# A change to a kernel

A Trainium2 kernel in raw Bass. Each change is traced through the code before it is run; then its result is given, and at the end why.

## The inputs

The reference program's inputs, by name, type and shape:

~~~text
x: float32 [1, 512, 1024]
ctx_2048: float32 [1, 8192, 1024]
mask_BxSxS2_ff0: float32 [1, 512, 8192]
L0_xattn_Wq: float32 [1024, 1024]
L0_xattn_bq: float32 [1024]
L0_xattn_Wk: float32 [1024, 1024]
L0_xattn_bk: float32 [1024]
L0_xattn_Wv: float32 [1024, 1024]
L0_xattn_bv: float32 [1024]
L0_attn_Wq: float32 [1024, 1024]
L0_attn_Wk: float32 [1024, 256]
L0_attn_Wv: float32 [1024, 256]
L0_attn_Wproj: float32 [1024, 1024]
L0_attn_q_gain: float32 [16]
L0_attn_q_A: float32 [1024, 16]
L0_attn_q_B: float32 [16, 1024]
L0_attn_k_A: float32 [1024, 16]
L0_attn_k_B: float32 [16, 256]
L0_attn_v_A: float32 [1024, 16]
L0_attn_v_B: float32 [16, 256]
L0_attn_p_A: float32 [1024, 16]
L0_attn_p_B: float32 [16, 1024]
L0_ffn_router_weight: float32 [16, 1024]
L0_ffn_e_bias: float32 [16]
L0_ffn_w_up: float32 [16, 1024, 512]
L0_ffn_w_down: float32 [16, 512, 1024]
L0_ffn_shared_up: float32 [1024, 2048]
L0_ffn_shared_down: float32 [2048, 1024]
~~~

## The kernel

This version passes the check below. Parts that the changes do not touch are left out, as marked.

~~~python
from contextlib import ExitStack
import numpy as np
import concourse.bass as bass
from concourse import mybir
F32 = mybir.dt.float32
F32R = mybir.dt.float32r
I32 = mybir.dt.int32
ALU = mybir.AluOpType
ACT = mybir.ActivationFunctionType
AX = mybir.AxisListType
P = 128
T = 512
D = 1024
TB = T // P
DB = D // P
W = 512
# ... lines 17 to 25 left out
class Memory:
    def __init__(self, nc, stack):
        self.nc, self.stack = nc, stack
    def sb(self, name, shape, dt=F32, stack=None):
        return (stack or self.stack).enter_context(self.nc.sbuf_tensor(name, shape, dt))
    def psum(self, name, shape, dt=F32, stack=None):
        return (stack or self.stack).enter_context(self.nc.psum_tensor(name, shape, dt))
    def sem(self, name):
        return self.stack.enter_context(self.nc.semaphore(name))
def make_identity(pool, ident, done):
    pool.memset(ident[:, :], 0.0).then_inc(done, 1)
    pool.wait_ge(done, 1)
    pool.affine_select(out=ident[:, :], in_=ident[:, :], compare_op=ALU.not_equal, fill=1.0,
                       base=0, pattern=[[-1, P]], channel_multiplier=1).then_inc(done, 1)
class LayerNorm:
    def __init__(self, m):
        self.bn_done = m.sem("ln_bn_done")
        self.aggr_done = m.sem("ln_aggr_done")
        self.eps_done = m.sem("ln_eps_done")
        self.rstd_done = m.sem("ln_rstd_done")
        self.xn_done = m.sem("ln_xn_done")
    def half_stats(self, dve, x, stats, tb, h):
        dve.bn_stats(stats[:, tb, h, :], x[:, tb, h * W:(h + 1) * W]).then_inc(self.bn_done, 1)
    def aggregate(self, dve, turn, stats, mean_var, tb):
        dve.wait_ge(self.bn_done, 2 * (TB * turn + tb) + 2)
        dve.bn_aggr(mean_var[:, tb, :], stats[:, tb, :, :]).then_inc(self.aggr_done, 1)
    def stats(self, dve, turn, x, stats, mean_var, tb):
        for h in range(2):
            self.half_stats(dve, x, stats, tb, h)
        self.aggregate(dve, turn, stats, mean_var, tb)
    def rstd(self, pool, turn, mean_var, rstd, consts, tb):
        n = TB * turn + tb
        pool.wait_ge(self.aggr_done, n + 1)
        pool.tensor_tensor(rstd[:, tb:tb + 1], mean_var[:, tb, 1:2], consts[:, 0:1],
                           ALU.add).then_inc(self.eps_done, 1)
        pool.wait_ge(self.eps_done, n + 1)
        pool.tensor_tensor(rstd[:, tb:tb + 1], rstd[:, tb:tb + 1], consts[:, 1:2],
                           ALU.pow).then_inc(self.rstd_done, 1)
    def norm(self, dve, turn, x, xn, mean_var, rstd, tb):
        dve.wait_ge(self.rstd_done, TB * turn + tb + 1)
        dve.tensor_scalar(xn[:, tb, :], x[:, tb, :], mean_var[:, tb, 0:1],
                          rstd[:, tb:tb + 1], ALU.subtract, ALU.mult).then_inc(self.xn_done, 1)
def cross_projections(nc, m, ins, resid, QT, K, V, raw, at, kv_loaded, ident, ln, weff, weff_stored):
    QT_hi, QT_lo = QT
    K_hi, K_lo = K
    V_hi, V_lo = V
    SCALE = 1.0 / float(np.sqrt(D))
    GROUPS = 6
    HALVES = 2 * GROUPS
    x_loaded = [m.sem(f"a_x_loaded{t}") for t in range(TB)]
    bias_loaded = m.sem("a_bias_loaded")
    w_loaded = [m.sem(f"a_w_loaded{h}") for h in range(2)]
    w_first = m.sem("a_w_first")
    ident_done = m.sem("a_ident_done")
    consts_done = m.sem("a_consts_done")
    xt_ready, xt_hi_done, xt_lo_done = m.sem("a_xt_ready"), m.sem("a_xt_hi"), m.sem("a_xt_lo")
    w_hi_done, w_split, w_used = m.sem("a_w_hi"), m.sem("a_w_split"), m.sem("a_w_used")
    out_ready, biased, out_hi, out_lo = (m.sem("a_out_ready"), m.sem("a_biased"),
                                         m.sem("a_out_hi"), m.sem("a_out_lo"))
    block_loaded, low_ready, low_done = m.sem("a_block_loaded"), m.sem("a_low_ready"), m.sem("a_low_done")
    LOW_SPLIT = 3
    with ExitStack() as stage:
        sb = lambda *a: m.sb(*a, stack=stage)
        stats = sb("a_stats", [P, TB, 2, 6])
        mean_var = sb("a_mean_var", [P, TB, 2])
        rstd = sb("a_rstd", [P, TB])
        consts = sb("a_consts", [P, 2])
        b_cols = sb("a_b_cols", [P, 2 * DB])
        bv_rows = at("a_bv_rows", [P, D], F32, "s_sb")
        tmp = at("a_tmp", [P, 2, W], F32, "s_sb", 4096)
        stack_mask = sb("a_stack_mask", [P, 2])
        p_raw, p_hi = at("a_p_raw", [P, 2, D], F32, "K_hi"), at("a_p_hi", [P, 2, D], F32R, "K_hi", 8192)
        p_s = at("a_p_s", [P, 2, D], F32R, "PT")
        w_block = at("a_w_block", [P, 4, W], F32, "K_lo", 8192)
        bank = m.psum("a_banks", [P, 8, W], stack=stage)
        xT_hi = V_hi[:, 1, :, :].rearrange("p b n -> p (b n)").rearrange("p (e t) -> p e t", t=T)
        xT_lo = V_lo[:, 1, :, :].rearrange("p b n -> p (b n)").rearrange("p (e t) -> p e t", t=T)
        def w_buf(t, w):
            return t[:, 1, 4 * (w % 2):4 * (w % 2) + 4, :]
        def out_tile(o, hi):
            g, i = divmod(o, 4)
            if g < 2:
                return (V_hi if hi else V_lo)[:, 0, i, g * W:(g + 1) * W]
            if g < 4:
                return (QT_hi if hi else QT_lo)[:, 4 * (g - 2) + i, :]
            return (K_hi if hi else K_lo)[:, 0, 4 * (g - 4) + i, :]
        def w_feature(x, w, j):
            return x[:, w % 2, j * W:(j + 1) * W]
        with nc.Block() as block:
            @block.sync
            def _(sp):
                def load_x(t):
                    sp.dma_start(resid[:, t, :], ins["x"][t]).then_inc(x_loaded[t], 16)
                def load_half(h):
                    sp.dma_start(raw[:, 0, h * D:(h + 1) * D],
                                 ins["xattn_w"][0][:, h * D:(h + 1) * D]).then_inc(w_first if h == 0 else w_loaded[0], 16)
                load_x(0)
                load_x(1)
                load_half(0)
                load_x(2)
                load_half(1)
                load_x(3)
                for w in range(1, HALVES):
                    if w >= 2:
                        sp.wait_ge(w_split, w + 2)
                    sp.dma_start(raw[:, w % 2, :], ins["xattn_w"][w]).then_inc(w_loaded[w % 2], 16)
                for n in range(2):
                    sp.wait_ge(w_split, HALVES + 2 + n)
                    sp.dma_start(raw[:, n, :], ins["kv"][n]).then_inc(kv_loaded[n], 16)
            @block.gpsimd
            def _(pool):
                pool.memset(consts[:, 0:1], LN_EPS).then_inc(consts_done, 1)
                pool.memset(consts[:, 1:2], -0.5).then_inc(consts_done, 1)
                make_identity(pool, ident, ident_done)
                pool.wait_ge(consts_done, 2)
                def first_weights_lo(j):
                    pool.wait_ge(w_hi_done, j + 1)
                    pool.tensor_tensor(w_buf(K_lo, 0)[:, j, :], w_feature(raw, 0, j), f32(w_buf(K_hi, 0)[:, j, :]),
                                       ALU.subtract).then_inc(w_split, 1)
                ln.rstd(pool, 0, mean_var, rstd, consts, 0)
                ln.rstd(pool, 0, mean_var, rstd, consts, 1)
                first_weights_lo(0)
                first_weights_lo(1)
                ln.rstd(pool, 0, mean_var, rstd, consts, 2)
                first_weights_lo(2)
                first_weights_lo(3)
                ln.rstd(pool, 0, mean_var, rstd, consts, 3)
                pool.dma_start(b_cols[:, :], ins["xattn_b_cols"]).then_inc(bias_loaded, 16)
                pool.dma_start(bv_rows[:, :], ins["xattn_bv"].to_broadcast([P, D])).then_inc(bias_loaded, 16)
                pool.dma_start(stack_mask[:, :], ins["stack_mask"][:, 2:4]).then_inc(bias_loaded, 16)
                pool.dma_start(p_raw[0:3 * RANK, :, :], ins["attn_p"]).then_inc(bias_loaded, 16)
                for n in range(4):
                    if n:
                        pool.wait_ge(weff_stored, 16 * n)
                    pool.dma_start(w_block[:, :, :], ins["attn_w"][6 + n].rearrange("p (b n) -> p b n", n=W)
                                   ).then_inc(block_loaded, 16)
                    pool.wait_ge(low_done, LOW_SPLIT + 4 * n + 4)
                    pool.dma_start(weff[n].rearrange("p (b n) -> p b n", n=W), w_block[:, :, :]).then_inc(weff_stored, 16)
            @block.tensor
            def _(pe):
                pe.wait_ge(ident_done, 2)
                def turn_x(t):
                    pe.wait_ge(ln.xn_done, t + 1)
                    for h in range(2):
# ... lines 170 to 172 left out
                        for i in range(4):
                            e = 4 * h + i
                            mm = pe.transpose(bank[:, 6 + n % 2, i * P:(i + 1) * P],
                                              resid[:, t, e * P:(e + 1) * P], ident[:, :])
# ... lines 177 to 221 left out
            @block.scalar
            def _(act):
                def weights_hi(w):
# ... lines 225 to 230 left out
                    act.activation(w_buf(K_hi, w), raw[:, w % 2, :].rearrange("p (e n) -> p e n", n=W),
                                   ACT.Copy).then_inc(w_hi_done, 1)
                def first_weights_hi(j):
                    act.wait_ge(w_first if j < 2 else w_loaded[0], 16)
                    act.activation(w_buf(K_hi, 0)[:, j, :], w_feature(raw, 0, j), ACT.Copy).then_inc(w_hi_done, 1)
# ... lines 236 to 257 left out
            @block.vector
            def _(dve):
                def weights_lo(w):
# ... lines 261 to 263 left out
                    dve.tensor_tensor(w_buf(K_lo, w), raw[:, w % 2, :].rearrange("p (e n) -> p e n", n=W),
                                      f32(w_buf(K_hi, w)), ALU.subtract).then_inc(w_split, 1)
                def x_stats(t):
                    dve.wait_ge(x_loaded[t], 16)
                    ln.stats(dve, 0, resid, stats, mean_var, t)
# ... lines 269 to 276 left out
                ln.norm(dve, 0, resid, resid, mean_var, rstd, 0)
                ln.norm(dve, 0, resid, resid, mean_var, rstd, 1)
# ... lines 279 to 282 left out
                ln.norm(dve, 0, resid, resid, mean_var, rstd, 2)
# ... lines 284 to 286 left out
                ln.norm(dve, 0, resid, resid, mean_var, rstd, 3)
# ... lines 288 to 292 left out
                for g in range(GROUPS):
# ... lines 294 to 300 left out
                    if g == 5:
                        dve.wait_ge(weff_stored, 64)
# ... lines 303 to 321 left out
                    if 2 * g + 3 < HALVES:
                        weights_lo(2 * g + 3)
                    if g == 0:
                        dve.tensor_copy(p_hi[0:3 * RANK, :, :], p_raw[0:3 * RANK, :, :]).then_inc(low_done, 1)
                        dve.wait_ge(low_done, 1)
                        for k in range(2):
                            dve.scalar_tensor_tensor(p_s[0:3 * RANK, k, :], f32(p_hi[0:3 * RANK, k, :]),
                                                     stack_mask[0:3 * RANK, k:k + 1], p_raw[0:3 * RANK, k, :],
                                                     ALU.mult, ALU.add).then_inc(low_done, 1)
H, HKV, HD = 16, 4, 64
GROUP = H // HKV
RANK = 16
RMS_EPS = float(np.finfo(np.float32).eps)
MASKED = -1e30
PAIRS = H // 2
UNITS = TB * PAIRS
PIECES = 3 * TB
CHUNKS = 16
STEPS = TB * CHUNKS
SPLITS = STEPS - TB
BODY = 2 * TB
Y_BANK, FILL_BANK = 4, 5
MINC = 10
MAXC = (2 * T - 16) // P + 16
ORDER = ((0, 0), (0, 1), (0, 2), (0, 3), (1, 0), (2, 0), (1, 1), (2, 1), (1, 2), (1, 3), (2, 2), (2, 3))
AHEAD = 7
FILLED = PIECES - AHEAD
TAKEN = [3 * i + 3 for i in range(FILLED)]
PIECE_SLOTS = {5: 5, 6: 9, 7: 13, 8: 19, 9: 25, 10: 31, 11: 37}
ROWS_SLOTS = {8: 28, 9: 30, 10: 40, 11: 42, 12: 55, 13: 57}
FILL_PARTS = (((0, 1), (2,)), ((3, 4), (5,)), ((6,), (7,)))
def route_rows(pe, out, F, first, last):
    for e in range(DB):
        w, rows = F["rw_pair"][:, e, :], slice(first, last)
# ... lines 356 to 362 stand in the diff
    PT_hi, PT_lo = PT
    names = """masked rowmax newmax stats_ready exp_done pt_ready pt_hi pt_lo pv_ready acc_done sum_done
        kv_hi kv_split recip zeros_done y_cleared scores_ready""".split()
    b = {n: m.sem("b_" + n) for n in names}
    mask_loaded = [m.sem(f"b_mask_loaded{i}") for i in range(4)]
    names = """tab_loaded consts_done causal_done ab_loaded table_hi table_split
        xt_ready xt_hi xt_lo w_hi w_split group_done lr_ready lr_hi lr_lo
        out_ready piece_copied piece_out ms_done rms_done gained normed cos_done sin_done
        rotated qk_ready qk_read v_step vss vnorm vn_done
        s_ready s_masked s_max s_exp pt_ready pt_act pt_dve y_ready recip_done y_done
        yv dot along y_out add_done""".split()
    s = {n: m.sem("c_" + n) for n in names}
    with ExitStack() as stage:
        sb = lambda *a: m.sb(*a, stack=stage)
        neg_rowmax = sb("b_neg_rowmax", [P, 2])
        neg_max = sb("b_neg_max", [P, 2, TB])
        change = sb("b_change", [P, TB])
        alpha = sb("b_alpha", [P, TB])
        rowsum = sb("b_rowsum", [P, TB])
        total = sb("b_total", [P, TB])
        stats, mean_var = sb("c_stats", [P, TB, 2, 6]), sb("c_mean_var", [P, TB, 2])
        rstd, consts = sb("c_rstd", [P, TB]), sb("c_consts", [P, 3])
        cos, sin = sb("c_cos", [P, TB, HD // 2]), sb("c_sin", [P, TB, HD // 2])
        gain, causal = sb("c_gain", [P, H]), sb("c_causal", [P, P])
        stack_mask = sb("c_stack_mask", [P, 5])
        vss, ms = sb("c_vss", [P, TB * HKV]), sb("c_ms", [P, 3, 8])
        s_neg_max, s_rowsum, recip = sb("c_neg_max", [P, 2, 2]), sb("c_rowsum", [P, 2, 2]), sb("c_recip", [P, 4, 2])
        dots = sb("c_dots", [P, 2, GROUP])
        bank = F["bank"]
        S_ps, T_ps = bank[:, 0:2, :], bank[:, 2:4, :]
        zeros = at("c_zeros", [P, D], F32, "lr")
        lr_s, lr_lo = at("c_lr_s", [P, T], F32R, "lr"), at("c_lr_lo", [P, T], F32R, "lr", 2048)
        qT, y = at("c_qT", [P, PAIRS, T], F32, "QT_hi"), at("c_y", [P, TB, D], F32, "QT_lo")
# ... lines 396 to 403 left out
        key_piece, piece = at("c_key_piece", [P, TB, W], F32, "s_sb"), at("c_piece", [P, 3, W], F32, "V_lo1")
        sq, cosp = at("c_sq", [P, 2, W], F32, "V_lo1", 6144), at("c_cosp", [P, 2, W], F32, "V_lo1", 10240)
        along = at("c_along", [P, 2, GROUP * HD], F32, "V_lo1", 14336)
        p_sb, pT_sb = at("c_probs", [P, 2, 2, W], F32, "s_sb"), at("c_PT", [P, 2, 2, W], F32, "PT")
        v_sq = at("c_v_sq", [P, TB * HKV * HD], F32, "PT")
# ... lines 409 to 419 left out
        def raw_tile(u):
            n = W if u % TB < 2 else D
            return raw[:, u % 2, :].rearrange("p (b n) -> p b n", n=n)
        def x_row(t):
            return raw[:, t // 2, (t % 2) * D:(t % 2 + 1) * D]
        def raw_loaded(eng, i, turn):
            eng.wait_ge(kv_loaded[i], 16 * (SPLITS // 2 + turn + 1))
        def w_piece(x, w):
            return x[:, (w // 2) % 2, 4 * (w % 2):4 * (w % 2) + 4, :]
        def w_raw(w):
            return raw[:, w % 2, :].rearrange("p (e n) -> p e n", n=W)
# ... lines 431 to 444 left out
            return ORDER[i][1]
        def last_of(t):
            return ORDER.index((2, t))
        def piece_row(i):
            return key_piece[:, i, :] if i < TB else piece[:, (i - TB) % 3, :]
        def by_heads(row, i):
            return row[:, 0:heads(i) * HD].rearrange("p (h d) -> p h d", d=HD)
        def half(row, i, k):
            return by_heads(row, i)[:, :, k * 32:(k + 1) * 32]
        def piece_bank(i):
            return bank[:, (2, 3, 4, 5, 7, 6, 4)[i] if i < AHEAD else FILL_BANK, :]
        def turn_bank(i):
            return bank[:, i % 2 if i < 5 else Y_BANK, :]
        def keys_of(u):
            return (u // PAIRS + 1) * P
        def s_banks(u):
            return bank[:, 2:4, :] if u % 2 == 0 else bank[:, 6:8, :]
        def slot_read(eng, k):
            for j, at_slot in PIECE_SLOTS.items():
                if at_slot == k:
                    eng.wait_ge(s["qk_read"], j + 1)
                    return True
            for n, at_slot in ROWS_SLOTS.items():
                if at_slot == k:
                    eng.wait_ge(s["xt_lo"], n + 1)
                    return True
            return False
        def passes(engine, step, after):
            for u in range(BODY):
                step(0, u, u)
            with engine.Fori(1, STEPS // BODY - 1) as it:
                for u in range(BODY):
                    step(it * BODY, u, BODY)
            last = STEPS - BODY
# ... lines 479 to 485 stand in the diff
                    sp.wait_ge(b["kv_split"], base + (u - 1))
                    sp.dma_start(raw[:, u % 2, :], ins["kv"][base + u]).then_inc(kv_loaded[u % 2], 16)
                with sp.Fori(1, SPLITS // 2) as it:
                    for u in range(2):
                        load(it * 2, u)
                def load_weights(w):
                    if w == 6:
                        sp.wait_ge(weff_stored, 64)
                    sp.dma_start(raw[:, w % 2, :], ins["attn_w"][w] if w < 6 else weff[w - 6]
                                 ).then_inc(kv_loaded[w % 2], 16)
                sp.wait_ge(b["kv_split"], SPLITS)
                load_weights(0)
                load_weights(1)
                for i in range(2):
                    sp.wait_ge(s["w_split"], i + 1)
                    sp.dma_start(raw[:, i, :].rearrange("p (t d) -> p t d", d=D),
                                 ins["x"][2 * i:2 * i + 2].rearrange("t p d -> p t d")).then_inc(kv_loaded[i], 16)
                sp.wait_ge(b["scores_ready"], STEPS)
                sp.dma_start(A_raw[:, :, :], ins["attn_A"]).then_inc(s["ab_loaded"], 16)
                sp.dma_start(B_raw[:, :, :], ins["attn_B"]).then_inc(s["ab_loaded"], 16)
                sp.wait_ge(s["xt_ready"], TB)
                load_weights(2)
                sp.wait_ge(s["xt_ready"], 2 * TB)
                load_weights(3)
                for w in range(4, 10):
                    sp.wait_ge(s["w_split"], w - 1)
                    load_weights(w)
                sp.wait_ge(s["qk_ready"], PIECES)
                for i in range(2):
                    sp.dma_start(F["s_raw"][:, i, :], ins["shared_w"][i]).then_inc(d[f"s_loaded{i}"], 16)
            @block.gpsimd
            def _(pool):
                for u in range(4):
                    pool.dma_start(s_sb[:, u, :], ins["mask"][u]).then_inc(mask_loaded[u], 16)
                pool.memset(zeros[:, :], 0.0).then_inc(b["zeros_done"], 1)
                pool.dma_start(cos[:, :, :], ins["cos"]).then_inc(s["tab_loaded"], 16)
                pool.dma_start(sin[:, :, :], ins["sin"]).then_inc(s["tab_loaded"], 16)
                pool.dma_start(gain[:, :], ins["gain"].to_broadcast([P, H])).then_inc(s["tab_loaded"], 16)
                pool.dma_start(stack_mask[:, :], ins["stack_mask"]).then_inc(s["tab_loaded"], 16)
# ... lines 525 to 530 left out
                with pool.Fori(1, STEPS // 4) as it:
                    for u in range(4):
                        pool.wait_ge(b["pt_ready"], it * 4 + (u - 3))
                        pool.dma_start(s_sb[:, u, :], ins["mask"][it * 4 + u]).then_inc(mask_loaded[u], 16)
                pool.wait_ge(s["consts_done"], 3)
                for t in range(TB):
                    ln.rstd(pool, 1, mean_var, rstd, consts, t)
# ... lines 538 to 573 left out
                def tables():
                    pool.wait_ge(s["piece_out"], PIECES)
                    pool.wait_ge(s["qk_ready"], PIECES)
                    for dst, src in ((F["rw"], ins["router_w"]), (F["tok_id"][:, :], ins["tok_id"]),
                                     (F["iota"], ins["iota"].to_broadcast([P, P])),
                                     (F["rank"][:, :], ins["rank"].to_broadcast([P, E])),
                                     (F["e_bias"][:, :], ins["e_bias"].to_broadcast([P, E]))):
# ... lines 581 to 598 left out
                for st in range(3, UNITS + 4):
# ... lines 600 to 609 left out
                    if st == 24:
                        ln.rstd(pool, 2, mean_var, rstd, consts, 0)
                    if st == 30:
                        ln.rstd(pool, 2, mean_var, rstd, consts, 1)
                        pool.wait_ge(s["xt_ready"], 4 * TB - 2)
                        pool.memset(f32(F["rw_pair"]), 0.0).then_inc(d["consts_done"], 1)
                ln.rstd(pool, 2, mean_var, rstd, consts, 2)
                ln.rstd(pool, 2, mean_var, rstd, consts, 3)
            @block.tensor
            def _(pe):
# ... lines 620 to 631 left out
                def transpose(base, u, known):
# ... lines 633 to 635 left out
                    for k in range(4):
                        mm = pe.transpose(T_ps[:, u % 2, k * P:(k + 1) * P],
                                          s_sb[:, u % 4, k * P:(k + 1) * P], ident[:, :])
# ... lines 639 to 661 left out
                def turn_x(t):
                    for h in range(2):
                        n = 2 * t + h
                        pe.wait_ge(ln.xn_done, TB + t + 1)
# ... lines 666 to 669 left out
                        for i in range(4):
                            e = 4 * h + i
                            mm = pe.transpose(xt_bank(n)[:, i * P:(i + 1) * P], x_row(t)[:, e * P:(e + 1) * P],
                                              ident[:, :])
# ... lines 674 to 707 left out
                def turn_piece(i):
# ... lines 709 to 713 left out
                    for k in range(4):
                        mm = pe.transpose(turn_bank(i)[:, k * P:(k + 1) * P],
                                          piece_row(i)[:, k * P:(k + 1) * P], ident[:, :])
# ... lines 717 to 757 left out
                def heads_transpose(u):
# ... lines 759 to 764 left out
                    for h in range(2):
                        for k in range(keys_of(u) // P):
                            mm = pe.transpose(bank[:, h, k * P:(k + 1) * P],
                                              p_sb[:, u % 2, h, k * P:(k + 1) * P], ident[:, :])
# ... lines 769 to 785 left out
                def turn_y(n):
                    t, h = divmod(n - 2 * TB, 2)
                    pe.wait_ge(s["y_out"], HKV * (t + 1))
                    for i in range(4):
                        e = 4 * h + i
                        mm = pe.transpose(xt_bank(n)[:, i * P:(i + 1) * P], y[:, t, e * P:(e + 1) * P], ident[:, :])
# ... lines 792 to 844 left out
                def turn_xn(t):
                    pe.wait_ge(ln.xn_done, 2 * TB + t + 1)
                    for h in range(2):
# ... lines 848 to 850 left out
                        for i in range(4):
                            e = 4 * h + i
                            mm = pe.transpose(xn_bank(n)[:, i * P:(i + 1) * P], F["xn"][:, t, e * P:(e + 1) * P],
                                              ident[:, :])
# ... lines 855 to 867 left out
            @block.scalar
            def _(act):
                act.wait_ge(b["zeros_done"], 1)
                act.dma_start(y_dram[MINC * P:, :].rearrange("(c p) d -> p c d", p=P),
# ... lines 872 to 885 left out
                def step(base, u, known):
# ... lines 887 to 892 left out
                    act.activation(s_sb[:, u % 4, :], s_sb[:, u % 4, :], ACT.Exp,
                                   bias=neg_max[:, (u // TB) % 2, qb:qb + 1],
                                   accum_out=rowsum[:, qb:qb + 1]).then_inc(b["exp_done"], 1)
                    if known < SPLITS:
                        act.wait_ge(kv_loaded[u % 2], base * 8 + 16 * (u // 2 + 1))
# ... lines 898 to 1026 left out
            @block.vector
            def _(dve):
# ... lines 1029 to 1032 left out
                def accumulate(base, u, known):
                    qb = u % TB
                    dve.wait_ge(b["pv_ready"], base + (u + 1))
                    if known < TB:
                        op = dve.tensor_copy(resid[:, qb, :], O_ps(u))
                    else:
                        op = dve.scalar_tensor_tensor(resid[:, qb, :], resid[:, qb, :], alpha[:, qb:qb + 1],
# ... lines 1040 to 1056 left out
                def add_x(t):
# ... lines 1058 to 1062 left out
                    dve.scalar_tensor_tensor(resid[:, t, :], resid[:, t, :], total[:, t:t + 1], x_row(t),
                                             ALU.mult, ALU.add).then_inc(b["recip"], 1)
                    dve.wait_ge(b["recip"], 2 * t + 2)
                    ln.stats(dve, 1, resid, stats, mean_var, t)
                def normalize(t):
                    dve.wait_ge(ln.rstd_done, TB + t + 1)
                    dve.tensor_scalar(x_row(t), resid[:, t, :], mean_var[:, t, 0:1], rstd[:, t:t + 1],
                                      ALU.subtract, ALU.mult).then_inc(ln.xn_done, 1)
                def step(base, u, known):
# ... lines 1072 to 1075 left out
                    dve.tensor_tensor(s_sb[:, u % 4, :], S_ps[:, u % 2, :], s_sb[:, u % 4, :],
                                      ALU.add).then_inc(b["masked"], 1)
                    dve.wait_ge(b["masked"], base + (u + 1))
                    if known < TB:
                        dve.tensor_reduce(now, s_sb[:, u % 4, :], AX.X, ALU.max,
                                          negate=True).then_inc(b["stats_ready"], 1)
                    else:
                        dve.tensor_reduce(neg_rowmax[:, u % 2:u % 2 + 1], s_sb[:, u % 4, :], AX.X, ALU.max,
# ... lines 1084 to 1198 left out
                def add_out(o):
                    t, c = divmod(o, 2)
                    dve.wait_ge(s["out_ready"], PIECES + o + 1)
                    dve.tensor_tensor(resid[:, t, c * W:(c + 1) * W], resid[:, t, c * W:(c + 1) * W],
                                      out_bank(o), ALU.add).then_inc(s["add_done"], 1)
                def half_stats(t, h):
                    dve.wait_ge(s["add_done"], 2 * t + h + 1)
                    ln.half_stats(dve, resid, stats, t, h)
                    if h:
                        ln.aggregate(dve, 2, stats, mean_var, t)
                def third_norm(t):
                    if t == 0:
                        dve.wait_ge(s["w_split"], 10)
                    ln.norm(dve, 2, resid, F["xn"], mean_var, rstd, t)
# ... lines 1213 to 1321 left out
F = 2048
# ... lines 1323 to 1336 left out
def ups_before(n):
    g, i = divmod(n, UNITS_A_GROUP)
    return UP_UNITS * g + min(i, UP_UNITS)
def downs_before(n):
    return n - ups_before(n)
def ffn_semaphores(m):
    names = """s_loaded0 s_loaded1 s_hi s_split unit_ready unit_relu unit_square unit_hi unit_lo unit_added
        tab_loaded consts_done xt_ready xt_hi_done xt_lo_done rw_hi_done rw_split logits_ready lg_read
        scored exp_done route mask_done pos_ready ab_done tok_ready meta_done xn_stored
        e_loaded0 e_loaded1 e_loaded2 e_loaded3 e_hi e_split e_used sp_waited
        idx_done idx_seen gathered tx_ready tx_hi tx_lo relu_done a_done ta_ready ta_hi ta_lo y_done y_stored
        rows_read add_done out_stored""".split()
    return {n: m.sem("d_" + n) for n in names}
def ffn_tiles(m, at, stage):
    F = {"xT_hi": at("d_xT_hi", [P, DB, T], F32R, "QT_hi"), "xT_lo": at("d_xT_lo", [P, DB, T], F32R, "s_sb"),
         "aT_hi": at("d_aT_hi", [P, 4, T], F32R, "V_hi"), "aT_lo": at("d_aT_lo", [P, 4, T], F32R, "V_hi", 8192),
         "a_first": at("d_a_first", [P, 4, T], F32, "V_hi", 8192),
         "s_hi": at("d_s_hi", [P, SHARED_RING, D], F32R, "K_hi", 16384),
         "s_lo": at("d_s_lo", [P, SHARED_RING, D], F32R, "K_lo", 16384),
         "s_raw": at("d_s_raw", [P, 2, D], F32, "V_lo1"),
         "e_hi": at("e_hi", [P, EXPERT_RING, D], F32R, "QT_lo"),
         "e_lo": at("e_lo", [P, EXPERT_RING, D], F32R, "V_hi1"),
         "e_raw": at("e_raw", [P, EXPERT_RAW, D], F32, "raw"),
         "a_e": at("e_a", [P, W], F32, "V_lo1", 8192), "r_e": at("e_relu", [P, W], F32, "V_lo1", 10240),
         "r_u": at("d_relu", [P, W], F32, "V_lo1", 12288), "a_u": at("d_square", [P, W], F32, "V_lo1", 14336),
         "xg": at("e_xg", [P, D], F32, "lr"), "y_sb": at("e_y", [P, D], F32, "V_lo"),
         "xgT_hi": at("e_xgT_hi", [P, DB, P], F32R, "V_lo", 4096),
         "xgT_lo": at("e_xgT_lo", [P, DB, P], F32R, "V_lo", 8192),
         "eaT_hi": at("e_aT_hi", [P, MI // P, P], F32R, "V_lo", 12288),
         "eaT_lo": at("e_aT_lo", [P, MI // P, P], F32R, "V_lo", 14336),
         "rank": m.sb("d_rank", [P, E], stack=stage), "tok_id": m.sb("d_tok_id", [P, TB], stack=stage),
         "e_bias": m.sb("d_e_bias", [P, E], stack=stage), "zero16": m.sb("d_zero16", [P, E], stack=stage)}
    F["xn"] = F["e_raw"]
    F["rw_pair"] = F["e_hi"][:, 2, :].rearrange("p (e n) -> p e n", n=P)
# ... lines 1371 to 1377 stand in the diff
        xT_hi, xT_lo, aT_hi, aT_lo = F["xT_hi"], F["xT_lo"], F["aT_hi"], F["aT_lo"]
        s_hi, s_lo, s_raw = F["s_hi"], F["s_lo"], F["s_raw"]
        e_hi, e_lo, e_raw = F["e_hi"], F["e_lo"], F["e_raw"]
        r_u, a_u, r_e, a_e = F["r_u"], F["a_u"], F["r_e"], F["a_e"]
        xg, y_sb = F["xg"], F["y_sb"]
        idx = sb("e_idx", [P, 1], I32)
        xgT_hi, xgT_lo, eaT_hi, eaT_lo = F["xgT_hi"], F["xgT_lo"], F["eaT_hi"], F["eaT_lo"]
        rank, tok_id, e_bias, zero16 = F["rank"], F["tok_id"], F["e_bias"], F["zero16"]
        slots_i, weights = sb("slots_i", [P, TOPK, TB], I32), sb("weights", [P, TOPK, TB])
        tokens_i, meta = sb("tokens_i", [P, NC, 1], I32), sb("meta", [P, NC + 2, 1], I32)
        small = lambda n: sb(n, [P, TB, EG])
        gmax, gscore, gleft, gkey, gpick, gmask = (small("d_gmax"), small("d_gscore"), small("d_gleft"),
                                                   small("d_gkey"), small("d_gpick"), small("d_gmask"))
        lg_lo = sb("d_lg_lo", [P, TB, E])
        top, wsum = sb("d_top", [P, TB]), sb("d_wsum", [P, TB])
        chunks, chunk_end = sb("d_chunks", [P, E]), sb("d_chunk_end", [P, E])
        first_slot = sb("d_first_slot", [P, E])
        kt = lambda n: sb(n, [P, TOPK, TB])
        pos, slot, chunk, lane = kt("d_pos"), kt("d_slot"), kt("d_chunk"), kt("d_lane")
        is_chunk = sb("d_is_chunk", [P, TOPK * TB, NC])
        expert = sb("d_expert", [P, NC])
        xn, rw_pair, ones, below, iota = F["xn"], F["rw_pair"], F["ones"], F["below"], F["iota"]
        score, biased, left, key, mask, pick0, pick1 = (
            r_e[:, i * TB * E:(i + 1) * TB * E].rearrange("p (t e) -> p t e", e=E) for i in range(7))
        pick = [pick0, pick1]
        lT = xg[:, 0:T]
        ended = xg[:, T + DB * E:T + DB * E + NC * E].rearrange("p (c e) -> p c e", e=E)
        is_lane = y_sb[:, :].rearrange("p (i n) -> p i n", n=P)
        rows = [e_raw[:, i, :] for i in range(4)] + [s_raw[:, i, :] for i in range(2)] + [xg[:, :], y_sb[:, :]]
        bank = F["bank"]
        H_BANK, A_BANK, X_BANK, Y_BANK, LOGIT_BANK = 2, 3, 4, 6, 4
        lgt = bank[:, 7, :].rearrange("p (t n) -> p t n", n=P)
        before = bank[:, 6, 0:TB * E].rearrange("p (t e) -> p t e", e=E)
        count = bank[:, 6, 128:144]
        tok_ps = bank[:, 6, 256:256 + NC]
        blocks = lambda ap: ap.rearrange("p (e t) -> p e t", t=P)
        wide = lambda ap: ap.rearrange("p (e n) -> p e n", n=W)
        def shared_place(i):
            if 4 <= i < 12:
                return e_hi[:, i - 4, :], e_lo[:, i - 4, :]
            if i >= 28:
                return e_hi[:, i - 28, :], e_lo[:, i - 28, :]
            return s_hi[:, i % SHARED_RING, :], s_lo[:, i % SHARED_RING, :]
        def shared_piece_free(eng, i, before_last=None):
            if i == 6:
                eng.wait_ge(s["logits_ready"], 1)
            elif 12 <= i < 16:
                eng.wait_ge(s["unit_ready"], i - 11)
            elif 16 <= i < 20:
                eng.wait_ge(s["unit_ready"], 24)
            elif 20 <= i < 24:
                eng.wait_ge(s["unit_ready"], 24 + i - 19)
            elif 24 <= i < 28:
                eng.wait_ge(s["unit_ready"], 36)
            elif i >= 28:
                eng.wait_ge(s["e_used"], before_last * 8 + 12)
        def shared_split(eng, i):
            eng.wait_ge(s["s_split"], i + 1)
        def unit_bank(n):
            return bank[:, n % 4 if n < 12 or n >= 42 else n % 2, :]
        def unit_bank_free(eng, n):
            if n >= 4 and n not in (42, 43):
                b = n - 4 if n < 14 or n >= 44 else n - 2
                if is_up(b):
                    eng.wait_ge(s["unit_relu"], ups_before(b + 1))
                else:
                    eng.wait_ge(s["unit_added"], downs_before(b + 1))
        def last_chunk(eng):
            eng.wait_ge(s["meta_done"], 1)
# ... lines 1447 to 1453 stand in the diff
                    if i >= 2:
                        shared_split(sp, i - 2)
                    sp.dma_start(s_raw[:, i % 2, :], ins["shared_w"][i]).then_inc(s[f"s_loaded{i % 2}"], 16)
                def load_expert(k, j, what, e):
                    if not isinstance(k, int) or k >= EXPERT_RAW:
                        sp.wait_ge(s["e_split"], k - EXPERT_RAW + 1)
                        sp.sem_inc(s["sp_waited"], 1)
                    src = ins["w_up"][e][:, 2 * j:2 * j + 2, :] if what == "up" else ins["w_down"][e][:, j, :]
                    dst = wide(e_raw[:, j, :]) if what == "up" else e_raw[:, j, :]
                    sp.dma_start(dst, src).then_inc(s[f"e_loaded{j}"], 16)
                def expert_of(c):
                    return sp.value_load(meta[0:1, c, 0:1], min_val=0, max_val=E - 1)
                def load_chunk_up(c, k):
                    e = expert_of(c)
                    for j in range(4):
                        load_expert(k + j, j, "up", e)
                def load_chunk_down(c, k):
                    e = expert_of(c)
                    for j in range(4):
                        load_expert(k + j, j, "down", e)
                load_shared(2)
                load_shared(3)
                sp.wait_ge(ln.xn_done, 3 * TB)
                sp.dma_start(xn_dram.rearrange("(t p) d -> p t d", p=P), xn[:, :, :]).then_inc(s["xn_stored"], 16)
                for i in range(4, 10):
                    load_shared(i)
                last = last_chunk(sp)
                sp.wait_ge(s["xn_stored"], 16)
                sp.wait_ge(s["xt_ready"], 2 * TB)
                load_chunk_up(0, 0)
                for i in range(10, 14):
                    load_shared(i)
                load_chunk_up(1, 4)
                load_shared(14)
# ... lines 1488 to 1506 left out
            @block.gpsimd
            def _(pool):
# ... lines 1509 to 1518 left out
                def gather(c):
# ... lines 1520 to 1525 left out
                    pool.indirect_dma_start(xg[:, :], None, xn_dram, bass.IndirectOffsetOnAxis(ap=idx[:, :], axis=0),
# ... lines 1527 to 1556 left out
                for i in range(TOPK * TB):
# ... lines 1558 to 1561 left out
                    pool.indirect_dma_start(rows[i], None, y_dram,
                                            bass.IndirectOffsetOnAxis(ap=slots_i[:, k, t:t + 1], axis=0),
                                            ).then_inc(rows_loaded[t], 16)
            @block.tensor
            def _(pe):
                def turn_logits():
                    pe.wait_ge(s["lg_read"], 1)
                    for t in range(TB):
                        mm = pe.transpose(lgt[:, t, :], lT[:, t * P:(t + 1) * P], ident[:, :])
# ... lines 1571 to 1596 left out
                def turn_rows(c, half):
# ... lines 1598 to 1601 left out
                    for i in range(4):
                        e = 4 * half + i
                        mm = pe.transpose(bank[:, X_BANK + half, i * P:(i + 1) * P], xg[:, e * P:(e + 1) * P],
                                          ident[:, :])
# ... lines 1606 to 1618 left out
                def turn_a(c):
# ... lines 1620 to 1622 left out
                    for f in range(4):
                        mm = pe.transpose(bank[:, A_BANK, f * P:(f + 1) * P], a_e[:, f * P:(f + 1) * P], ident[:, :])
# ... lines 1625 to 1719 left out
            @block.scalar
            def _(act):
# ... lines 1722 to 1725 left out
                def load_shared(i):
                    shared_split(act, i - 2)
                    act.dma_start(s_raw[:, i % 2, :], ins["shared_w"][i]).then_inc(s[f"s_loaded{i % 2}"], 16)
# ... lines 1729 to 1763 left out
                def y(c, k_end):
# ... lines 1765 to 1769 left out
                    act.dma_start(y_dram.rearrange("(c p) d -> c p d", p=P)[c], y_sb[:, :]).then_inc(s["y_stored"], 16)
# ... lines 1771 to 1875 left out
                for t in range(TB - 1):
                    act.wait_ge(s["add_done"], t + 1)
                    act.dma_start(out[t], resid[:, t, :]).then_inc(s["out_stored"], 16)
                for c in range(2):
                    act.wait_ge(s["unit_added"], 31 + c)
                    act.wait_ge(s["add_done"], TB)
                    act.dma_start(out[TB - 1][:, c * W:(c + 1) * W],
                                  resid[:, TB - 1, c * W:(c + 1) * W]).then_inc(s["out_stored"], 16)
                act.wait_ge(s["out_stored"], 16 * (TB + 1))
            @block.vector
            def _(dve):
# ... lines 1887 to 1903 left out
                def add_unit(n):
# ... lines 1905 to 1908 left out
                    dst = resid[:, t, c * W:(c + 1) * W]
# ... lines 1910 to 2132 left out
                def add_rows(t):
                    dve.wait_ge(rows_loaded[t], 16 * TOPK)
                    for k in range(TOPK):
# ... lines 2136 to 2140 left out
                        op = dve.scalar_tensor_tensor(resid[:, t, :], rows[i], weights[:, k, t:t + 1],
                                                      resid[:, t, :], ALU.mult, ALU.add)
                        op.then_inc(s["rows_read"] if k == 0 else s["add_done"], 1)
                for n in range(40, 43):
                    add_unit(n)
                add_rows(0)
                add_unit(43)
                add_rows(1)
                add_unit(44)
                add_unit(45)
                add_rows(2)
                add_rows(3)
                dve.wait_ge(s["add_done"], TB)
                for n in range(46, 48):
                    add_unit(n)
def build(nc, ins, out):
    xn_dram = nc.dram_tensor("xn_dram", (T, D), F32, kind="Internal").ap()
    weff = nc.dram_tensor("weff_dram", (4, P, 4 * W), F32, kind="Internal").ap()
    y_dram = nc.dram_tensor("y_dram", (MAXC * P, D), F32, kind="Internal").ap()
    with ExitStack() as stack:
        m = Memory(nc, stack)
        resid = m.sb("resid", [P, TB, D])
        ident = m.sb("ident", [P, P])
        ln = LayerNorm(m)
        with ExitStack() as stage:
            sizes = {"QT_hi": 16384, "QT_lo": 16384, "K_hi": 32768, "V_hi": 32768, "K_lo": 32768, "V_lo": 32768,
                     "raw": 16384, "s_sb": 8192, "PT": 8192, "lr": 4096}
            arena = m.sb("arena", [P, sum(sizes.values()) // 4], stack=stage)
            starts, end = {}, nc.sbuf_base - sum(sizes.values())
            for n, size in sizes.items():
                starts[n], end = end, end + size
            starts["V_hi1"], starts["V_lo1"] = starts["V_hi"] + 16384, starts["V_lo"] + 16384
            def at(name, shape, dt, region, extra=0):
                return nc.alloc_sbuf_tensor_at(name, shape, dt, offset=starts[region] + extra)
            QT = [at(n, [P, DB, T], F32R, n) for n in ("QT_hi", "QT_lo")]
            K = [at(n, [P, 2, DB, W], F32R, n) for n in ("K_hi", "K_lo")]
            V = [at(n, [P, 2, 4, D], F32R, n) for n in ("V_hi", "V_lo")]
            raw = at("raw", [P, 2, 2048], F32, "raw")
            s_sb = at("b_scores", [P, 4, W], F32, "s_sb")
            PT = [at(n, [P, 2, W], F32R, "PT", i * 4096) for i, n in enumerate(("b_PT_hi", "b_PT_lo"))]
            kv_loaded = [m.sem(f"kv_loaded{i}") for i in range(2)]
            weff_stored = m.sem("weff_stored")
# ... lines 2183 to 2190 stand in the diff
    col = lambda v: v.reshape(DB, P).T
    pieces = lambda w, cols: w.reshape(-1, 4, P, cols, W).transpose(3, 0, 2, 1, 4).reshape(-1, P, 4 * W)
    x, ctx = a["x"][0], a["ctx_2048"][0]
    past = ctx[:ctx.shape[0] - T]
    k = past.reshape(-1, T, 2, 4, P).transpose(0, 2, 4, 3, 1).reshape(-1, 2, P, 4 * W)
    v = past.reshape(-1, 2, 2, P, D).transpose(0, 1, 3, 2, 4).reshape(-1, 2, P, 2 * D)
    mask = a["mask_BxSxS2_ff0"][0].reshape(TB, P, -1, W).transpose(2, 0, 1, 3)
    att = lambda n: a["L0_attn_" + n]
    ffn = lambda n: a["L0_ffn_" + n]
    A, B, low_p = np.zeros((D, P), f), np.zeros((P, 3 * W), f), np.zeros((3 * RANK, 2, D), f)
    for i in range(3):
        A[:, 32 * i:32 * i + 16], A[:, 32 * i + 16:32 * i + 32] = att("k_A"), att("v_A")
        B[32 * i:32 * i + 16, 0:256], B[32 * i + 16:32 * i + 32, 256:512] = att("k_B"), att("v_B")
        low_p[16 * i:16 * i + 16, 0], low_p[16 * i:16 * i + 16, 1] = att("p_A").T, att("p_B")
    A[:, 96:112], A[:, 112:128] = att("q_A"), att("q_A")
    B[96:112, 512:], B[112:128, 512:] = att("q_B"), att("q_B")
    low = np.zeros((P, 5), f)
    low[64:96, 0] = low[32:64, 1] = low[112:128, 1] = low[16:32, 2] = low[32:48, 3] = -1.0
    low[96:112, 4] = 1.0
    up = ffn("shared_up").reshape(DB, P, 4, 4, P).transpose(2, 3, 1, 0, 4).reshape(4, 4, P, D)
    down = ffn("shared_down").reshape(4, 4, P, D)
    inv_freq = f(1.0) / f(10000.0) ** (np.arange(0, HD, 2, dtype=f) / f(HD))
    angle = (np.arange(T, dtype=f)[:, None] * inv_freq[None, :]).astype(np.float64)
    table = lambda t: c(t.astype(f).reshape(TB, P, HD // 2).transpose(1, 0, 2))
    return {
        "x": c(x.reshape(TB, P, D)),
        "xattn_w": c(np.concatenate([pieces(a["L0_xattn_W" + n].T, 2) for n in "vqk"])),
        "xattn_b_cols": c(np.concatenate([col(a["L0_xattn_bq"]), col(a["L0_xattn_bk"])], 1)),
        "xattn_bv": c(a["L0_xattn_bv"].reshape(1, D)),
        "kv": c(np.concatenate([k, v], 1).reshape(-1, P, 2048)),
        "mask": c(np.concatenate([mask[-1:], mask[:-1]]).reshape(-1, P, W)),
        "attn_w": c(pieces(np.concatenate([att("Wk"), att("Wv"), att("Wq"), att("Wproj")], 1), 5)),
        "attn_A": c(A.reshape(DB, P, P).transpose(1, 0, 2)),
        "attn_B": c(B.reshape(P, 3, W)),
# ... lines 2225 to 2230 left out
        "router_w": c(ffn("router_weight").T.reshape(DB, P, E).transpose(1, 0, 2)),
        "e_bias": c(ffn("e_bias").reshape(1, E)),
# ... lines 2233 to 2235 left out
        "w_up": c(ffn("w_up").reshape(E, DB, P, MI).transpose(0, 2, 1, 3)),
        "w_down": c(ffn("w_down").reshape(E, MI // P, P, D).transpose(0, 2, 1, 3)),
    }
def kernel(**inputs):
# ... lines 2240 to 2243 left out
    ins = {n: nc.dram_tensor(n, v.shape, mybir.dt.from_np(v.dtype), kind="ExternalInput").ap()
           for n, v in arrays.items()}
    out = nc.dram_tensor("out", (TB, P, D), F32, kind="ExternalOutput").ap()
    build(nc, ins, out)
    result = run_bass_kernel_spmd(nc, [arrays], core_ids=[0]).results[0]["out"]
    return result.reshape(1, T, D)
~~~

## The check

Each version is built for the chip and then run in the instruction-level simulator with its race detector on. The run must end, and the outputs must be finite and agree with the reference within bounds. A version can fail by a data race, a semaphore race, a deadlock, NaN or inf, wrong values, a read of memory that it has not written, or a refusal by the build. The simulator fills memory that was never written with NaN and refuses most reads of bytes that still belong to an earlier tile.

## Change 1, to the kernel above

~~~diff
--- before.py
+++ after.py
@@ -356,7 +356,7 @@
         pe.matmul(out[:, rows], w, F["xT_hi"][:, e, rows], start=e == 0, stop=False)
         mm = pe.matmul(out[:, rows], w, F["xT_lo"][:, e, rows], start=False, stop=e == DB - 1)
     return mm
-def attention(nc, m, ins, resid, QT, K, V, raw, s_sb, PT, at, kv_loaded, ident, y_dram, ln, d, F, weff, weff_stored):
+def attention(nc, block, m, ins, resid, QT, K, V, raw, s_sb, PT, at, kv_loaded, ident, y_dram, ln, d, F, weff, weff_stored):
     QT_hi, QT_lo = QT
     K_hi, K_lo = K
     V_hi, V_lo = V
@@ -479,7 +479,7 @@
             for u in range(BODY):
                 step(last, u, last + u)
             after(STEPS)
-        with nc.Block() as block:
+        if True:
             @block.sync
             def _(sp):
                 def load(base, u):
@@ -1371,7 +1371,7 @@
     F["rw"] = F["xg"][:, T:T + DB * E].rearrange("p (e n) -> p e n", n=E)
     F["ones"], F["below"], F["iota"] = (F["a_e"][:, i * P:(i + 1) * P] for i in range(3))
     return F
-def ffn(nc, m, ins, resid, ident, xn_dram, y_dram, ln, out, s, F):
+def ffn(nc, block, m, ins, resid, ident, xn_dram, y_dram, ln, out, s, F):
     rows_loaded = [m.sem(f"d_rows{t}") for t in range(TB)]
     with ExitStack() as stage:
         sb = lambda *a: m.sb(*a, stack=stage)
@@ -1447,7 +1447,7 @@
             return eng.value_load(meta[0:1, NC, 0:1], min_val=MINC - 1, max_val=MAXC - 1)
         def chunk_before_last(eng):
             return eng.value_load(meta[0:1, NC + 1, 0:1], min_val=MINC - 2, max_val=MAXC - 2)
-        with nc.Block() as block:
+        if True:
             @block.sync
             def _(sp):
                 def load_shared(i):
@@ -2183,8 +2183,9 @@
             cross_projections(nc, m, ins, resid, QT, K, V, raw, at, kv_loaded, ident, ln, weff, weff_stored)
             d, F = ffn_semaphores(m), ffn_tiles(m, at, stage)
             F["bank"] = m.psum("banks", [P, 8, W], stack=stage)
-            attention(nc, m, ins, resid, QT, K, V, raw, s_sb, PT, at, kv_loaded, ident, y_dram, ln, d, F, weff, weff_stored)
-            ffn(nc, m, ins, resid, ident, xn_dram, y_dram, ln, out, d, F)
+            block = stage.enter_context(nc.Block())
+            attention(nc, block, m, ins, resid, QT, K, V, raw, s_sb, PT, at, kv_loaded, ident, y_dram, ln, d, F, weff, weff_stored)
+            ffn(nc, block, m, ins, resid, ident, xn_dram, y_dram, ln, out, d, F)
 def lay_out(a):
     f = np.float32
     c = np.ascontiguousarray
~~~

### Trace

1. The hunks in order.
   - `attention(nc, block, m, ...)` gains a parameter `block`.
   - Attention's `with nc.Block() as block:` becomes `if True:`. The bodies under it stay.
   - `ffn(nc, block, m, ...)` gains the same parameter.
   - ffn's `with nc.Block() as block:` becomes `if True:`.
   - `build` opens one block with `stage.enter_context(nc.Block())`, after `F["bank"]`, and passes it to both calls. No buffer, bank, semaphore, shape or wait value changes. What goes is the boundary between the two blocks: each engine may begin its ffn stream while others are still in attention.

2. Names and lifetimes. The call order `nc, block, m, ins, ...` agrees with both signatures. `F["bank"]` is entered before the block, so the exit stack closes the block before it frees the PSUM tensor. `@block.sync`, `@block.gpsimd`, `@block.tensor`, `@block.scalar` and `@block.vector` are now each applied twice to one object. No printed line shows what a second application does. In the intended reading each engine's stream continues. No refusal follows from the printed lines.

3. Small SBUF tensors. Attention allocates from its own `stage`, and those bytes are released when it returns. ffn then allocates `idx`, `slots_i`, `weights`, `tokens_i`, `meta`, `gmax` and others over them. Attention's first allocations are `neg_rowmax` (8 B), `neg_max` (32 B), four of 16 B, `stats` (192 B), `mean_var` (32 B), `rstd` (16 B) and `consts` (12 B). So ffn's early tensors can cover `mean_var` and `rstd`. Can an ffn write reach them before `third_norm(3)` reads them? DVE performs that read, and its routing writes need logits, which need `turn_xn(3)` behind `xn_done` 12.

4. The same question for the other writers. Pool ends attention with `ln.rstd(pool, 2, ..., 3)`, which waits `aggr_done` 4*2+3+1 = 12, then `eps_done` 12, and raises `rstd_done` to 12. DVE's norm waits for that 12, so every Pool read of `consts` and `mean_var` precedes DVE's ffn writes. Pool itself could enter ffn while `third_norm(3)` reads `rstd`. Its printed ffn work is `gather(c)`, using `idx` and needing tokens produced by routing, and the final gathers using `slots_i`. Both depend on the router. Lines 1509 to 1518 are left out. The tensors a Pool prologue would plausibly fill (`zero16`, `rank`, `tok_id`, `e_bias`) are in `ffn_tiles`, outside the reused range. No overlap is shown.

5. ACT's accesses to attention's small tensors include the exponentials' biases and the accumulator outputs. The probabilities feed y, which feeds the projection, `out_ready`, `add_out` and the third norm. DVE can only be beyond `third_norm(3)` after these. Routing writes by ACT need logits, which need xT made from `F["xn"]`, so they come after the norms too.

6. First SP trips in ffn. `load_shared(2)` has i = 2, so `shared_split(sp, 0)` waits `s_split` 1 before overwriting `s_raw[:, 0]`; i = 3 waits 2. Pieces 0 and 1 were loaded in attention after `qk_ready` PIECES = 12. Might the new load hit `piece` or `sq` in V_lo1, still read? Piece 0 was already written over those bytes inside attention and must have been split first, so the new load is later still. The xn store waits `ln.xn_done` 12, the last norm of turn 2. That closes its read of `xn`.

7. Middle and late SP trips. `load_chunk_up(0, 0)` writes `e_raw`, the same bytes as `xn`. It stands behind `xn_stored` 16 and `xt_ready` 2*TB = 8, so both readers, the store and the transposes, are finished. `load_chunk_up(1, 4)` waits `e_split` 1 to 4. Neither used the block boundary. The last shared trips, i ≥ 28, wait `e_used` at `before_last * 8 + 12`.

8. Shared weights. `s_hi` is at K_hi + 16384. `w_piece` for w = 6 and 7 gives (w//2)%2 = 1, the same half, so the projection weights are there. Could piece 0's split overwrite them before PE has read them? A splitter past attention is late: DVE has passed `add_out(7)`, which waits `out_ready` 12+7+1 = 20, the last projection. Pool's `aggr_done` 12 stands behind it. ACT's final attention work is not printed, but the transposes of `turn_xn(3)` follow the projection on PE, and the skill's tensor page says matmuls complete in program order. Any ACT evacuation of the transposes of `turn_xn(3)` therefore follows the weight reads.

9. The expert ring. `e_hi` slots 0 to 3 lie in QT_lo (`y`), 4 to 7 in K_hi's first half (w = 8, 9). Shared pieces 4 to 11 go there. Piece 6 lands in slot 2, which is `rw_pair`, and waits `logits_ready` 1. The other slots' old readers are y transposes and projection matmuls, both before the third norm.

10. PSUM. `unit_bank(n)` for n = 0..3 is banks 0 to 3 and `unit_bank_free` adds no wait. Could PE write there while DVE still reads `out_bank(o)` or an engine reads `xn_bank(n)`? PE's `turn_xn(3)` waits `xn_done` 12, which comes after all eight `add_out`, so `out_bank` is closed. An up unit reads `xT_hi` and `xT_lo`, whose completed copies are also the reads of `xn_bank`. The exact unit wait is left out, but the tensors crossing this point already need counters for their data. At n = 4, b = 0 and the wait is `unit_relu` `ups_before(1)`, so reuse is ordered.

11. DRAM and counters. DMA completion has its own semaphores (`y_cleared`, `xn_stored`, `weff_stored`, `s_loaded`). All counts continue upward across the two functions: `ln` uses turn 2 up to 12, and `s_loaded0` gets its next increment only after a split of piece 0. No clear between the blocks is printed, so no wait value depends on one. Every engine still runs attention before ffn, so no new cycle arises.

12. Weighing. The riskiest new accesses are the ffn small tensors over `mean_var` and `rstd`, closed by the logits' dependence on `xn_done` 12 and by `rstd_done` 12, and PE's first unit banks, closed by `xn_done` 12 and the xT dependence. What remains open is in unprinted prologues and in applying one block's decorators twice. If something fails, an unordered access to reused SBUF or a bank is the likeliest form. The forecast is a pass.

Verdict before the run: it passes the check (chance of passing: 66 in 100).

### Result

The version passed the check.

## Why change 1 passed

A near version failed with a data race:

~~~text
RaceCondition: Single-core race (core 0)
WRITE(b_scores_56) without proper synchronization with prior op WRITE(a_tmp_61) which is DVE instruction #86, but this WRITE is only synchronized with DVE instructions through #84. The current op is SDMA packets on SWDGE queue 0 (qPoolDynamic) engines 0,1,2,3,4,5,6,7,8,9,10,11,12,13,14,15 (#14 on engine 0).
[cut]
~~~

From that version to this one:

~~~diff
--- before.py
+++ after.py
@@ -66,5 +66,5 @@
         dve.tensor_scalar(xn[:, tb, :], x[:, tb, :], mean_var[:, tb, 0:1],
                           rstd[:, tb:tb + 1], ALU.subtract, ALU.mult).then_inc(self.xn_done, 1)
-def cross_projections(nc, block, m, ins, resid, QT, K, V, raw, at, kv_loaded, ident, ln, weff, weff_stored):
+def cross_projections(nc, m, ins, resid, QT, K, V, raw, at, kv_loaded, ident, ln, weff, weff_stored):
     QT_hi, QT_lo = QT
     K_hi, K_lo = K
@@ -112,5 +112,5 @@
         def w_feature(x, w, j):
             return x[:, w % 2, j * W:(j + 1) * W]
-        if True:
+        with nc.Block() as block:
             @block.sync
             def _(sp):
@@ -2179,10 +2179,10 @@
             s_sb = at("b_scores", [P, 4, W], F32, "s_sb")
             PT = [at(n, [P, 2, W], F32R, "PT", i * 4096) for i, n in enumerate(("b_PT_hi", "b_PT_lo"))]
-            block = stage.enter_context(nc.Block())
             kv_loaded = [m.sem(f"kv_loaded{i}") for i in range(2)]
             weff_stored = m.sem("weff_stored")
-            cross_projections(nc, block, m, ins, resid, QT, K, V, raw, at, kv_loaded, ident, ln, weff, weff_stored)
+            cross_projections(nc, m, ins, resid, QT, K, V, raw, at, kv_loaded, ident, ln, weff, weff_stored)
             d, F = ffn_semaphores(m), ffn_tiles(m, at, stage)
             F["bank"] = m.psum("banks", [P, 8, W], stack=stage)
+            block = stage.enter_context(nc.Block())
             attention(nc, block, m, ins, resid, QT, K, V, raw, s_sb, PT, at, kv_loaded, ident, y_dram, ln, d, F, weff, weff_stored)
             ffn(nc, block, m, ins, resid, ident, xn_dram, y_dram, ln, out, d, F)
~~~

Merging blocks removes their boundary, so each engine may begin the next function while others finish the previous one. The easiest place to break is the start of attention. Pool issues `pool.dma_start(s_sb[:, u, :], ins["mask"][u])` for four slots with no wait.

`a_tmp` sits in region `"s_sb"` at byte 4096 and is 4096 bytes long, so it covers slots 2 and 3. In `cross_projections`, Pool's last printed instruction starts the final `weff` store, and DVE waits for that store with `dve.wait_ge(weff_stored, 64)` at `g == 5`. Pool can therefore run ahead of later DVE writes of `tmp`.

The near version gave `cross_projections` the shared block. The message reports exactly this pair: the DMA's `WRITE(b_scores_56)` against `WRITE(a_tmp_61)`, DVE #86, ordered only through #84. The slot is not named; 2 or 3 follows from the layout.

Here `cross_projections` keeps `with nc.Block() as block:`, and `block = stage.enter_context(nc.Block())` comes after it, so that boundary still orders the mask loads.

The merged attention and ffn boundary has waits of its own: `sp.wait_ge(ln.xn_done, 3 * TB)`, `shared_split(sp, i - 2)`, and `xt_ready` 8 before `load_chunk_up(0, 0)`. The deciding rule comes from the message and the code: bytes that another engine used last need a wait, a barrier or a block boundary before they are reused.

On a chip. No chip run of this version is shown, and a pass in the simulator leaves that open.

The trace in hindsight. The forecast was right. One sentence of step 7 is false: the `e_used` wait at `before_last * 8 + 12` stands in `shared_piece_free`, which guards the places in `shared_place` that the splits write, while SP's printed `load_shared` calls only `shared_split`. The slip does not touch the verdict. Otherwise steps 6 and 7 carry most of it: `xn_done` 12, `s_split` 1 and 2, and `xt_ready` 8 recount correctly and close SP's first ffn writes. Steps 3 to 5 and 8 to 10 order the small tensors, weights and banks through the third norm.

The trace never says that `cross_projections` keeps its own block, nor looks at Pool's mask loads without a wait over `a_tmp`, which is where the near version broke. Step 4 rests on a guess about Pool's left-out ffn prologue; steps 8 and 10 lean on unprinted ACT work and unit waits. The pass settles, for the simulator, the doubts of steps 2 and 12 about decorators applied twice and unseen prologues.

To carry over. When block boundaries are merged, take each engine's first writes after every old boundary, DMA loads without a wait above all, and find the wait that orders them after other engines' last accesses to the same arena bytes. Note also which boundary the change leaves standing.
